# PSUM bank assignment and bank-release waits for the DFT step of a raw-semaphore GNN kernel

A Trainium2 kernel in raw Bass, reviewed for correctness before it was run.

## The reference

~~~python
import numpy as np
import jax
import jax.numpy as jnp
def _softmax(x, axis=-1):
    return jax.nn.softmax(x, axis=axis)
def _gelu(x):
    return jax.nn.gelu(x, approximate=True)
def _silu(x):
    return jax.nn.silu(x)
def _sigmoid(x):
    return jax.nn.sigmoid(x)
def _layernorm(x, axis=-1, eps=1e-5):
    m = jnp.mean(x, axis=axis, keepdims=True)
    v = jnp.var(x, axis=axis, keepdims=True)
    return (x - m) / jnp.sqrt(v + eps)
def _scatter_add(tgt, idx, src, axis=0):
    return tgt.at[idx].add(src)
def _segment_sum(src, seg, n):
    return jax.ops.segment_sum(src, seg, n)
kernel_name = 'mk_adj_preln_d2_adj_256_422be1'
def setup_inputs(seed: int = 0):
    np.random.seed(seed)
    _w = jnp.asarray
    def _rec_inputs():
        import jax
        import jax.numpy as jnp
        _gk = jax.random.key(seed)
        x = -0.0002928 + 1 * jax.random.normal(jax.random.fold_in(_gk, 1), (64, 256, 256), jnp.float32)
        _a = jax.random.bernoulli(jax.random.fold_in(_gk, 2), 0.03125, (64, 256, 256))
        _a = jnp.logical_or(_a, jnp.swapaxes(_a, -1, -2))
        _a = jnp.logical_or(_a, jnp.eye(256, dtype=bool))
        _af = _a.astype(jnp.float32)
        _af = _af * jax.random.uniform(jax.random.fold_in(_gk, 3), (64, 256, 256), jnp.float32, 0.05, 1)
        adj = _af
        return x, adj
    x, adj = _rec_inputs()
    def _L0_gnn_setup():
        import jax, jax.numpy as jnp
        import numpy as np
        B, N, DIN, DOUT = (16, 1024, 256, 256)
        key = jax.random.key(seed)
        k1, k2, k3, k4 = jax.random.split(key, 4)
        x = jax.random.normal(k1, (B, N, DIN), dtype=jnp.float32)
        adj = jax.random.uniform(k2, (B, N, N), dtype=jnp.float32)
        W = jax.random.normal(k3, (DOUT, DIN), dtype=jnp.float32) * (1.0 / np.sqrt(DIN))
        b = jax.random.normal(k4, (DOUT,), dtype=jnp.float32) * 0.01
        return {'x': x, 'adj': adj, 'W': W, 'b': b}
    _L0_gnn_all = _L0_gnn_setup()
    _L0_gnn_in = {k: v for k, v in _L0_gnn_all.items() if k in ('W', 'b', )}
    del _L0_gnn_all
    def _L1_gnn_setup():
        import jax, jax.numpy as jnp
        import numpy as np
        from jax import lax
        DIM = 256
        EPS = 1e-05
        def _bn(h, g, b, m, v):
            scale = g / jnp.sqrt(v + EPS)
            return h * scale[None, :, None] + (b - m * scale)[None, :, None]
        def _conv1d(h, w, pad):
            return lax.conv_general_dilated(h, w, window_strides=(1,), padding=[(pad, pad)], dimension_numbers=('NCH', 'OIH', 'NCH'))
        key = jax.random.key(seed)
        ks = jax.random.split(key, 16)
        bs, n, d = (16, 2048, DIM)
        s = 0.05
        return {'x': jax.random.normal(ks[0], (bs, n, d), jnp.float32), 'mask': jnp.ones((bs, n, n), jnp.float32), 'w_se': jax.random.normal(ks[1], (3, d), jnp.float32) * s, 'b_se': jnp.zeros((3,), jnp.float32), 'conv1_w': jax.random.normal(ks[2], (d, d, 1), jnp.float32) * s, 'bn1_g': jnp.ones((d,), jnp.float32), 'bn1_b': jnp.zeros((d,), jnp.float32), 'bn1_m': jnp.zeros((d,), jnp.float32), 'bn1_v': jnp.ones((d,), jnp.float32), 'conv2_w': jax.random.normal(ks[3], (d, d, 17), jnp.float32) * s, 'bn2_g': jnp.ones((d,), jnp.float32), 'bn2_b': jnp.zeros((d,), jnp.float32), 'bn2_m': jnp.zeros((d,), jnp.float32), 'bn2_v': jnp.ones((d,), jnp.float32), 'w_msg': jax.random.normal(ks[4], (d, d), jnp.float32) * s, 'b_msg': jnp.zeros((d,), jnp.float32), 'w_ih': jax.random.normal(ks[5], (3 * d, 2 * d), jnp.float32) * s, 'b_ih': jnp.zeros((3 * d,), jnp.float32), 'w_hh': jax.random.normal(ks[6], (3 * d, d), jnp.float32) * s, 'b_hh': jnp.zeros((3 * d,), jnp.float32)}
    _L1_gnn_all = _L1_gnn_setup()
    _L1_gnn_in = {k: v for k, v in _L1_gnn_all.items() if k in ('w_se', 'b_se', 'conv1_w', 'bn1_g', 'bn1_b', 'bn1_m', 'bn1_v', 'conv2_w', 'bn2_g', 'bn2_b', 'bn2_m', 'bn2_v', 'w_msg', 'b_msg', 'w_ih', 'b_ih', 'w_hh', 'b_hh', )}
    del _L1_gnn_all
    return {
        "x": x,
        "adj": adj,
        "L0_gnn_W": _L0_gnn_in["W"],
        "L0_gnn_b": _L0_gnn_in["b"],
        "L1_gnn_w_se": _L1_gnn_in["w_se"],
        "L1_gnn_b_se": _L1_gnn_in["b_se"],
        "L1_gnn_conv1_w": _L1_gnn_in["conv1_w"],
        "L1_gnn_bn1_g": _L1_gnn_in["bn1_g"],
        "L1_gnn_bn1_b": _L1_gnn_in["bn1_b"],
        "L1_gnn_bn1_m": _L1_gnn_in["bn1_m"],
        "L1_gnn_bn1_v": _L1_gnn_in["bn1_v"],
        "L1_gnn_conv2_w": _L1_gnn_in["conv2_w"],
        "L1_gnn_bn2_g": _L1_gnn_in["bn2_g"],
        "L1_gnn_bn2_b": _L1_gnn_in["bn2_b"],
        "L1_gnn_bn2_m": _L1_gnn_in["bn2_m"],
        "L1_gnn_bn2_v": _L1_gnn_in["bn2_v"],
        "L1_gnn_w_msg": _L1_gnn_in["w_msg"],
        "L1_gnn_b_msg": _L1_gnn_in["b_msg"],
        "L1_gnn_w_ih": _L1_gnn_in["w_ih"],
        "L1_gnn_b_ih": _L1_gnn_in["b_ih"],
        "L1_gnn_w_hh": _L1_gnn_in["w_hh"],
        "L1_gnn_b_hh": _L1_gnn_in["b_hh"],
    }
def reference(x, adj, L0_gnn_W, L0_gnn_b, L1_gnn_w_se, L1_gnn_b_se, L1_gnn_conv1_w, L1_gnn_bn1_g, L1_gnn_bn1_b, L1_gnn_bn1_m, L1_gnn_bn1_v, L1_gnn_conv2_w, L1_gnn_bn2_g, L1_gnn_bn2_b, L1_gnn_bn2_m, L1_gnn_bn2_v, L1_gnn_w_msg, L1_gnn_b_msg, L1_gnn_w_ih, L1_gnn_b_ih, L1_gnn_w_hh, L1_gnn_b_hh):
    import jax
    import jax.numpy as jnp
    def _L0_gnn_ref(x, adj, W, b):
        import jax, jax.numpy as jnp
        import numpy as np
        B, N, DIN, DOUT = (16, 1024, 256, 256)
        n = adj.shape[-1]
        adj_hat = adj + jnp.eye(n, dtype=adj.dtype)
        deg = jnp.sum(adj_hat, axis=-1)
        d_inv_sqrt = jnp.where(deg > 0, deg ** (-0.5), 0.0)
        norm_adj = d_inv_sqrt[:, :, None] * adj_hat * d_inv_sqrt[:, None, :]
        agg = jnp.einsum('bnm,bmf->bnf', norm_adj, x)
        out = jnp.einsum('bnf,of->bno', agg, W) + b
        return jax.nn.relu(out)
    def _L1_gnn_ref(x, mask, w_se, b_se, conv1_w, bn1_g, bn1_b, bn1_m, bn1_v, conv2_w, bn2_g, bn2_b, bn2_m, bn2_v, w_msg, b_msg, w_ih, b_ih, w_hh, b_hh):
        import jax, jax.numpy as jnp
        import numpy as np
        from jax import lax
        DIM = 256
        EPS = 1e-05
        def _bn(h, g, b, m, v):
            scale = g / jnp.sqrt(v + EPS)
            return h * scale[None, :, None] + (b - m * scale)[None, :, None]
        def _conv1d(h, w, pad):
            return lax.conv_general_dilated(h, w, window_strides=(1,), padding=[(pad, pad)], dimension_numbers=('NCH', 'OIH', 'NCH'))
        d = x.shape[-1]
        xc = jnp.transpose(x, (0, 2, 1))
        h = _bn(_conv1d(xc, conv1_w, 0), bn1_g, bn1_b, bn1_m, bn1_v)
        h = jax.nn.relu(h)
        h = _bn(_conv1d(h, conv2_w, 8), bn2_g, bn2_b, bn2_m, bn2_v)
        x_conv = jnp.transpose(jax.nn.relu(h + xc), (0, 2, 1))
        s = x @ w_se.T + b_se
        sq = jnp.sum(s * s, axis=-1)
        dist = sq[:, :, None] + sq[:, None, :] - 2.0 * jnp.einsum('bnd,bmd->bnm', s, s)
        A = jnp.exp(-dist) * mask
        msg = jax.nn.relu(x @ w_msg.T + b_msg)
        x_nmp = jnp.einsum('bnm,bmd->bnd', A, msg)
        x_in = jnp.concatenate([x_conv, x_nmp], axis=-1)
        gi = x_in @ w_ih.T + b_ih
        gh = x @ w_hh.T + b_hh
        gi_r, gi_z, gi_n = (gi[..., :d], gi[..., d:2 * d], gi[..., 2 * d:])
        gh_r, gh_z, gh_n = (gh[..., :d], gh[..., d:2 * d], gh[..., 2 * d:])
        r = jax.nn.sigmoid(gi_r + gh_r)
        z = jax.nn.sigmoid(gi_z + gh_z)
        nn_ = jnp.tanh(gi_n + r * gh_n)
        return (1.0 - z) * nn_ + z * x
    h = jnp.maximum(_layernorm(x, axis=-1), 0.0)
    x = x + _L0_gnn_ref(h, adj, L0_gnn_W, L0_gnn_b)
    h = jnp.maximum(_layernorm(x, axis=-1), 0.0)
    x = x + _L1_gnn_ref(h, adj, L1_gnn_w_se, L1_gnn_b_se, L1_gnn_conv1_w, L1_gnn_bn1_g, L1_gnn_bn1_b, L1_gnn_bn1_m, L1_gnn_bn1_v, L1_gnn_conv2_w, L1_gnn_bn2_g, L1_gnn_bn2_b, L1_gnn_bn2_m, L1_gnn_bn2_v, L1_gnn_w_msg, L1_gnn_b_msg, L1_gnn_w_ih, L1_gnn_b_ih, L1_gnn_w_hh, L1_gnn_b_hh)
    return x
_drawn_inputs = setup_inputs
def setup_inputs(seed=0):
    import zlib
    import numpy as np
    out = dict(_drawn_inputs(seed))
    spreads = {'L1_gnn_b_se': (0.0, 0.8),
     'L1_gnn_bn1_g': (1.0, 0.2),
     'L1_gnn_bn1_b': (0.0, 0.1),
     'L1_gnn_bn1_m': (0.0, 0.1),
     'L1_gnn_bn1_v': (1.0, 0.6),
     'L1_gnn_bn2_g': (1.0, 0.2),
     'L1_gnn_bn2_b': (0.0, 0.512),
     'L1_gnn_bn2_m': (0.0, 0.408),
     'L1_gnn_bn2_v': (1.0, 0.6),
     'L1_gnn_b_msg': (0.0, 0.1),
     'L1_gnn_b_ih': (0.0, 0.31),
     'L1_gnn_b_hh': (0.0, 0.404)}
    factors = {'L0_gnn_b': 8.0}
    for name, (base, spread) in spreads.items():
        noise = np.random.default_rng([zlib.crc32(name.encode()), seed]).standard_normal(out[name].shape)
        drawn = base * np.exp(spread * noise) if base else spread * noise
        out[name] = jnp.asarray(drawn.astype(out[name].dtype))
    for name, factor in factors.items():
        out[name] = (out[name] * factor).astype(out[name].dtype)
    return out
~~~

## The kernel before

This version failed with a data race:

~~~text
PsumBankConflict: PSUM bank conflict (core 0): PE WRITE(P4) and the earlier Activation READ(P4) both use PSUM bank 4, partitions 0-31, and nothing orders them: the earlier instruction is Activation instruction #1166 and engine PE is only synchronized with Activation instructions through #1162. Two engines may not access one 2048-byte PSUM bank within the same 32-partition quadrant at the same time, reads included and whether or not their bytes overlap (here partitions 0-127 on Activation and 0-127 on PE): the bank is one single-ported RAM per partition and the hardware does not arbitrate. On trn2 the NEFF runs to completion and NRT reports TRAINIUM_NC_ERROR_TYPE_PSUM_COLLISION (NRT_EXEC_COMPLETED_WITH_ERR, code 1004), a colliding read can return corrupted data and a colliding Activation or DVE write is mostly dropped; measured for every pairing of a PE write, an Activation read or write and a DVE read or write in one block, clean across quadrants and across banks. Order the two with a semaphore wait, or put them on different banks. (neuron-cc's scheduler fences such pairs, in a pass concourse does not run; Tile serializes the accesses to each PSUM bank.)
Prior Instruction I-4538 : ACT TensorCopy out=[dt.float32r@xfh_set+3088:[[6144, 128], [128, 2], [1, 16]]] in=[dt.float32@P4_set:[[512, 128], [16, 2], [32, 16]]]  update:S[xfa]++1
[cut]
~~~

Parts that the change does not touch are left out, as marked.

~~~python
from contextlib import ExitStack
import numpy as np
import concourse.bass as bass
from concourse import mybir
F32 = mybir.dt.float32
F32R = mybir.dt.float32r
ACT = mybir.ActivationFunctionType
ALU = mybir.AluOpType
AX_X = mybir.AxisListType.X
NT = 32
EPS = 1e-5
TINY = 1e-30
def dft_table():
    f = np.zeros((128, 10, 32))
    t = np.arange(128)[:, None]
    s = t - 16 * np.arange(-1, 9)[None, :] + 8
    inside = (s >= 0) & (s < NT)
    for r in range(32):
        k = r if r < 16 else (16 if r == 16 else r - 16)
        v = np.cos(2 * np.pi * k * s / NT) if r <= 16 else -np.sin(2 * np.pi * k * s / NT)
        f[:, :, r] = np.where(inside, v, 0.0)
    return np.ascontiguousarray(f.reshape(128, 320).astype(np.float32))
def idft_table():
    g = np.zeros((4, 32, 4, 16))
    s = np.arange(16) + 8
    for r in range(32):
        k = r if r < 16 else (16 if r == 16 else r - 16)
        v = np.cos(2 * np.pi * k * s / NT) if r <= 16 else -np.sin(2 * np.pi * k * s / NT)
        v = v * ((1.0 if k in (0, 16) else 2.0) / NT)
        for q in range(4):
            g[q, r, q, :] = v
# ... lines 32 to 54 left out
    return done
NAMES = """
half one ident_in col_in eye2_in w0_in b0_in tt_in w1_in se_in bm_in ft_in gt_in
consts crs diag rows normrow w1s chi clo ones
ldx0 ldx1 ldx2 ldx3 lda ldw0 ldw1 ldw2 ldw3 st0 ag0a ag0 deg0 degm rs0 dd sd sbias hd hdhi hdlo ajt raw ah ajhi ajlo agg aghi aglo
out0 u x2 sx20 sx21 st1 ag1a ag1 rs1 n1b xn xnt xt sxt xxhi xxlo s uv cm0 cm1 tcm0 tcm1 h1 sh1 mshi mslo
dist af am axhi axlo nmp nm snm wfm wfe
zero ldh0 ldh1 h1hi h1lov h1lop dft whole xfa xfl xfd wfh wflv wflp frq yoa yov sy00 sy01 sy10 sy11
lwg0 lwg1 lwg2 lwg3 lwg4 lwg5 wghi wg ly0 ly1 ly2 lxn0 lxn1 lnm0 lnm1 nmhi nmlov nmlop xnhi xnlov xnlop
idf xct xchi xclo ghn gr gin gz gn tr v w nn tz dl e oo lx20 lx21 ot osb so0 so1
""".split()
def gnn_kernel(nc, x, adj, w0t, w1mt, wset, wgt, w2r, bc, cols, ftab, gtab, ttab, eye, out):
    NB = x.shape[0]
    NP, NG = NB // 2, NB // 4
    NW = -(-256 // 7)
    x_v = x.rearrange("b (t p) c -> b p t c", p=128)
    adj_v = adj.rearrange("b (t p) m -> b p t m", p=128)
    out_v = out.rearrange("b (t p) c -> b p t c", p=128)
    x2_d = nc.dram_tensor("x2_d", (NB, 128, 512), F32, kind="Internal").ap()
    h1_d = nc.dram_tensor("h1_d", (NB, 128, 512), F32, kind="Internal").ap()
    xn_d = nc.dram_tensor("xn_d", (NP, 128, 2, 2, 256), F32, kind="Internal").ap()
    y_d = nc.dram_tensor("y_d", (NB, 16, 32, 256), F32, kind="Internal").ap()
    nm_d = nc.dram_tensor("nm_d", (NB, 128, 512), F32, kind="Internal").ap()
    with ExitStack() as ctx:
        S = {n: ctx.enter_context(nc.semaphore(n)) for n in NAMES}
        P = [ctx.enter_context(nc.psum_tensor(f"P{i}", [128, 512], F32)) for i in range(8)]
        def sb(scope, name, shape, dt=F32):
            return scope.enter_context(nc.sbuf_tensor(name, shape, dt))
        def hl(scope, name, shape):
            return [sb(scope, f"{name}{h}", shape, F32R) for h in "hl"]
        ident = sb(ctx, "ident", [128, 128])
        col = sb(ctx, "col", [128, 32])
        cold = sb(ctx, "cold", [128, 24])
        ft = hl(ctx, "ft", [128, 320])
        gt = sb(ctx, "gt", [128, 64])
        bse = col[:, 28:29]
        b2, hrz, hn_b, n_b = cold[:, 6:8], cold[:, 8:12], cold[:, 12:14], col[:, 20:22]
        filter_part = ExitStack()
        wf = sb(filter_part, "wf", [128, 32, 2, 256])
        p1 = ExitStack()
        sb(p1, "spare", [128, 8704])
        hdx = hl(p1, "hdx", [128, 2, 256])
        ajh = [sb(p1, f"ajh{i}", [128, 512], F32R) for i in range(2)]
        ajl = [sb(p1, f"ajl{i}", [128, 512], F32R) for i in range(2)]
        hd = sb(p1, "hd", [128, 2, 256])
        ah = sb(p1, "ah", [128, 512])
        xs = [sb(p1, f"x{i}", [128, 2, 256]) for i in range(4)]
        a_ = sb(p1, "a", [128, 2, 256])
        wc = [sb(p1, f"wc{i}", [119, 256]) for i in range(4)]
        eye2 = sb(p1, "eye2", [128, 512])
        tt_w = sb(p1, "tt_w", [119, 224])
        st_ft = sb(p1, "st_ft", [128, 320])
        w0 = hl(p1, "w0", [128, 2, 256])
        w1m = hl(p1, "w1m", [128, 2, 512])
        wse = hl(p1, "wse", [128, 2, 128])
        b0 = sb(p1, "b0", [128, 256])
        b1m = sb(p1, "b1m", [128, 512])
        s2 = sb(p1, "s2", [128, 256])
        half = sb(p1, "half", [128, 4])
        sm = [sb(p1, f"sm{i}", [128, 64]) for i in range(7)]
        at = [sb(p1, f"at{i}", [128, 512]) for i in range(6)]
        ag = hl(p1, "ag", [128, 512])
        x2 = [sb(p1, f"x2{i}", [128, 2, 256]) for i in range(2)]
        xn = sb(p1, "xn", [128, 2, 256])
        xt = sb(p1, "xt", [128, 512])
        xx = hl(p1, "xx", [128, 512])
        stage = ExitStack()
        st_w0 = sb(stage, "st_w0", [128, 2, 256])
        st_w1 = sb(stage, "st_w1", [128, 2, 512])
        st_se = sb(stage, "st_se", [128, 2, 128])
        ones = sb(stage, "ones", [128, 128])
        diag = sb(stage, "diag", [128, 6, 128])
        s1r = sb(stage, "s1r", [128, 256])
        stage.close()
        ms = hl(p1, "ms", [128, 2, 256])
        ax = hl(p1, "ax", [128, 512])
        nm = sb(p1, "nm", [128, 512])
        uv = sb(p1, "uv", [128, 2, 256])
        tcm = sb(p1, "tcm", [128, 2, 512])
        h1 = sb(p1, "h1", [128, 2, 256])
        af = sb(p1, "af", [128, 512])
        p1.close()
        filter_part.close()
        p2 = ExitStack()
        wfl = sb(p2, "wfl", [128, 32, 2, 256], F32R)
        h1s = [sb(p2, f"h1s{i}", [128, 512]) for i in range(2)]
        h1x = hl(p2, "h1x", [128, 512])
        whole = sb(p2, "whole", [128, 2, 2, 512])
        xf = hl(p2, "xf", [128, 2, 16, 3, 4, 16])
        wfh = sb(p2, "wfh", [128, 16, 2, 2, 256], F32R)
        yo = [sb(p2, f"yo{i}", [128, 4, 256]) for i in range(2)]
        st_last = sb(p2, "st_last", [128, 768])
        p2.close()
        yt = [sb(ctx, f"yt{i}", [128, 4, 256]) for i in range(3)]
        nms = [sb(ctx, f"nms{i}", [128, 2, 256]) for i in range(2)]
        xnf = [sb(ctx, f"xnf{i}", [128, 2, 2, 256]) for i in range(2)]
        x2l = [sb(ctx, f"x2l{i}", [128, 512]) for i in range(2)]
        xct = [sb(ctx, f"xct{i}", [128, 2, 256]) for i in range(2)]
        xnx, nmx = [], []
        for i in range(2):
            xnx.append([sb(ctx, f"xnx{h}{i}", [128, 2, 512], F32R) for h in "hl"])
            nmx.append([sb(ctx, f"nmx{h}{i}", [128, 2, 512], F32R) for h in "hl"])
        st_wg = sb(ctx, "st_wg", [128, 5, 768])
        sb(ctx, "gap", [128, 256])
        xcx = [[sb(ctx, f"xcx{h}{i}", [128, 2, 2, 256], F32R) for h in "hl"] for i in range(2)]
        oo = [sb(ctx, f"oo{i}", [128, 2, 2, 256]) for i in range(2)]
        tr = sb(ctx, "tr", [128, 512])
        tz = sb(ctx, "tz", [128, 512])
        gn = sb(ctx, "gn", [128, 512])
        nn = sb(ctx, "nn", [128, 512])
        sb(ctx, "gap2", [128, 4096])
        wg = hl(ctx, "wg", [128, 6, 768])
        raw_wg = [st_wg[:, c, :] for c in range(5)] + [st_last[:, :]]
        AJ, OUT0, NMP, WF, DIST, AG, SXN, CM1, CM0 = 0, 1, 2, 3, 3, 4, 5, 6, 7
        AHEAD, TURNS = NB + 3, NB + 9
        DFT_BANKS = ((0, 1), (0, 4), (1, 4), (6, 7))
        def dft_banks(b):
            return DFT_BANKS[b] if b < 4 else ((4, 5), (6, 7))[b % 2]
        def loaded(b, ring):
            return 16 * (b // ring + 1)
        def parts(b):
            return min(7, 256 - 7 * b)
        cut = {}
        for b in range(4):
            for h in range(2):
                cut[b, h] = len(cut)
        for g in range(NG):
            for u in range(8):
                if g and u < 2:
                    for j in (4 * g + 2 * u, 4 * g + 1 + 2 * u):
                        cut[j, 1] = len(cut)
                if g + 1 < NG and u >= 4:
                    for j in {4: (0, 1), 5: (2,), 6: (3,), 7: ()}[u]:
                        cut[4 * g + 4 + j, 0] = len(cut)
        def cuts(b, h):
            return 2 * (cut[b, h] + 1)
        def stays(b, h):
            return b < 4 or b % 4 >= 2
        def live(i, lag, n=NB):
            return 0 <= i - lag < n
        def first_sync(e, i):
            if live(i, 8):
                b = i - 8
                e.wait_ge(S["nm"], b + 1)
                e.e.dma_start(nm_d[b], nm[:, :]).then_inc(S["snm"], 16)
            if live(i, 0):
                e.wait_ge(S["x2"], i - 3)
                e.e.dma_start(xs[i % 4][:, :, :], x_v[i]).then_inc(S[f"ldx{i % 4}"], 16)
                e.wait_ge(S["ajt"], i)
                e.wait_ge(S["deg0"], i)
                e.e.dma_start(a_[:, :, :], adj_v[i]).then_inc(S["lda"], 16)
            if live(i, 6, NW):
                j = i - 6
                e.wait_ge(S["wfm"], j - 3)
                e.e.dma_start(wc[j % 4][0:17 * parts(j), :],
                              w2r[119 * j:119 * j + 17 * parts(j), :]).then_inc(S[f"ldw{j % 4}"], 16)
            if live(i, 7):
                b = i - 7
                e.wait_ge(S["h1"], b + 1)
                e.e.dma_start(h1_d[b], h1[:, :, :].rearrange("p t c -> p (t c)")).then_inc(S["sh1"], 16)
            if live(i, 4):
                b = i - 4
                e.wait_ge(S["x2"], b + 1)
                e.e.dma_start(x2_d[b], x2[b % 2][:, :, :].rearrange("p t c -> p (t c)")).then_inc(S[f"sx2{b % 2}"], 16)
            if live(i, 5):
                b = i - 5
                e.wait_ge(S["xt"], b + 1)
                e.e.dma_start(xn_d[b // 2][:, :, b % 2, :],
                              xt[:, :].rearrange("p (c t) -> p c t", c=2)).then_inc(S["sxt"], 16)
        def first_scalar(e, i):
            if live(i, 2):
                b = i - 2
                e.wait_ge(S["hd"], b + 1)
                e.wait_ge(S["agg"], b)
                e.e.copy(hdx[0][:, :, :], hd[:, :, :]).then_inc(S["hdhi"], 1)
            if live(i, 5):
                b = i - 5
                e.wait_ge(S["xt"], b + 1)
                e.wait_ge(S["cm1"], b)
                e.wait_ge(S["cm0"], b)
                e.wait_ge(S["s"], b)
                e.e.copy(xx[0][:, :], xt[:, :]).then_inc(S["xxhi"], 1)
            if live(i, 6):
                b = i - 6
                e.wait_ge(S["dist"], b + 1)
                e.wait_ge(S["axlo"], b)
                e.e.activation(af[:, :], P[DIST][:, :], ACT.Exp, scale=2.0).then_inc(S["af"], 1)
            if live(i, 1):
                b = i - 1
                e.wait_ge(S["ajt"], b + 1)
                e.wait_ge(S["am"], b - 5)
                e.e.copy(at[b % 6][:, :], P[AJ][:, :]).then_inc(S["raw"], 1)
            if live(i, 6):
                b = i - 6
                e.wait_ge(S["tcm0"], b + 1)
                e.wait_ge(S["tcm1"], b + 1)
                e.wait_ge(S["nmp"], b)
                e.e.activation(ms[0][:, :, :], tcm[:, :, 256:512], ACT.Relu).then_inc(S["mshi"], 1)
            if live(i, 4):
                b = i - 4
                m = sm[b % 7]
                e.wait_ge(S["n1b"], b + 1)
                e.wait_ge(S["xnt"], b)
                for n in range(2):
                    t = e.e.activation(xn[:, n, :], x2[b % 2][:, n, :], ACT.Relu,
                                       bias=m[:, 38 + n:39 + n], scale=m[:, 36 + n:37 + n])
                t.then_inc(S["xn"], 1)
            if live(i, 1):
                b = i - 1
                e.wait_ge(S["ah"], b + 1)
                e.wait_ge(S["agg"], b - 1)
                e.e.copy(ajh[b % 2][:, :], ah[:, :]).then_inc(S["ajhi"], 1)
            if live(i, 2):
                b = i - 2
                e.wait_ge(S["agg"], b + 1)
                e.wait_ge(S["out0"], b)
                e.e.copy(ag[0][:, :], P[AG][:, :]).then_inc(S["aghi"], 1)
            if live(i, 5):
                b = i - 5
                e.wait_ge(S["s"], b + 1)
                e.wait_ge(S["dist"], b)
                e.wait_ge(S["col_in"], 16)
                e.wait_ge(S["ones"], 1)
                e.e.activation(uv[0:32, :, :], P[SXN][0:32, 0:256].unsqueeze(1).broadcast_to((32, 2, 256)),
                               ACT.Identity, bias=bse[0:32, :])
                e.e.activation(uv[32:64, 1, :], P[SXN][32:64, 0:256], ACT.Square, bias=bse[32:64, :])
                e.e.activation(uv[64:96, 0, :], P[SXN][64:96, 0:256], ACT.Square,
                               bias=bse[64:96, :]).then_inc(S["uv"], 1)
            if live(i, 6):
                b = i - 6
                e.wait_ge(S["am"], b + 1)
                e.wait_ge(S["nmp"], b)
                e.e.copy(ax[0][:, :], af[:, :]).then_inc(S["axhi"], 1)
            if live(i, 7):
                b = i - 7
# ... lines 290 to 301 left out
            if live(i, 6):
                b = i - 6
                e.wait_ge(S["tcm0"], b + 1)
                e.wait_ge(S["tcm1"], b + 1)
                e.wait_ge(S["sh1"], 16 * b)
                e.e.activation(h1[:, :, :], tcm[:, :, 0:256], ACT.Relu).then_inc(S["h1"], 1)
# ... lines 308 to 322 left out
        def first_vector(e, i):
# ... lines 324 to 328 left out
            if live(i, 6):
# ... lines 330 to 334 left out
                e.wait_ge(S["bm_in"], 16)
                e.e.tensor_tensor(tcm[:, 0, :], P[CM0][:, :], b1m[:, :], ALU.add).then_inc(S["tcm0"], 1)
            if live(i, 5):
                b = i - 5
# ... lines 339 to 424 left out
            if live(i, 5):
# ... lines 426 to 428 left out
                e.wait_ge(S["h1"], b)
                e.e.tensor_tensor(tcm[:, 1, :], P[CM1][:, :], b1m[:, :], ALU.add).then_inc(S["tcm1"], 1)
        def first_gpsimd(e, i):
            if live(i, 4):
# ... lines 433 to 450 left out
            if live(i, 6):
                b = i - 6
                e.wait_ge(S["af"], b + 1)
                e.wait_ge(S["raw"], b + 1)
                e.e.tensor_tensor(af[:, :], af[:, :], at[b % 6][:, :], ALU.mult).then_inc(S["am"], 1)
                e.wait_ge(S["axhi"], b + 1)
                e.wait_ge(S["nmp"], b)
                e.e.tensor_tensor(ax[1][:, :], af[:, :], ax[0][:, :], ALU.subtract).then_inc(S["axlo"], 1)
            if live(i, 1):
                b = i - 1
                e.wait_ge(S["ajhi"], b + 1)
                e.wait_ge(S["agg"], b - 1)
                e.e.tensor_tensor(ajl[b % 2][:, :], ah[:, :], ajh[b % 2][:, :], ALU.subtract).then_inc(S["ajlo"], 1)
        def first_tensor(e, i):
            if live(i, 1):
                b = i - 1
                e.wait_ge(S["lda"], 16 * (b + 1))
                e.wait_ge(S["ident_in"], 16)
                e.wait_ge(S["ah"], b)
                for m in range(2):
                    for n in range(2):
                        t = e.e.transpose(P[AJ][:, m * 256 + n * 128:m * 256 + n * 128 + 128],
                                          a_[:, n, m * 128:m * 128 + 128], ident[:, :])
                t.then_inc(S["ajt"], 1)
            if live(i, 3):
                b = i - 3
                e.wait_ge(S["aghi"], b + 1)
                e.wait_ge(S["aglo"], b + 1)
                e.wait_ge(S["u"], b)
                e.wait_ge(S["clo"], 1)
                for n in range(2):
                    t = multiply(e.e, mm3([{f: h[:, f * 256 + n * 128:f * 256 + n * 128 + 128] for f in range(2)}
                                           for h in ag],
                                          [{f: h[:, f, :] for f in range(2)} for h in w0],
                                          P[OUT0][:, n * 256:n * 256 + 256], True, True, [(0, 0), (1, 1)]))
                t.then_inc(S["out0"], 1)
            if live(i, 7):
                b = i - 7
                e.wait_ge(S["mshi"], b + 1)
                e.wait_ge(S["mslo"], b + 1)
                e.wait_ge(S["axhi"], b + 1)
                e.wait_ge(S["axlo"], b + 1)
                e.wait_ge(S["nm"], b)
                for d in range(2):
                    t = multiply(e.e, mm3([{m: h[:, m, d * 128:d * 128 + 128] for m in range(2)} for h in ms],
                                          [{m: h[:, m * 256:m * 256 + 256] for m in range(2)} for h in ax],
                                          P[NMP][:, d * 256:d * 256 + 256], True, True, [(0, 0), (1, 1)]))
                t.then_inc(S["nmp"], 1)
            if live(i, 9, NW):
                j = i - 9
                n = parts(j)
                e.wait_ge(S[f"ldw{j % 4}"], loaded(j, 4))
                e.wait_ge(S["tt_in"], 16)
                e.wait_ge(S["wfe"], j)
                e.wait_ge(S["af"], i - 5)
                for c in range(2):
                    t = e.e.matmul(P[WF][:, c * 224:c * 224 + 32 * n], wc[j % 4][0:17 * n, c * 128:c * 128 + 128],
                                   tt_w[0:17 * n, 0:32 * n], start=True, stop=True, skip_group_check=True)
                t.then_inc(S["wfm"], 1)
            if live(i, 2):
                b = i - 2
                e.wait_ge(S["hdhi"], b + 1)
                e.wait_ge(S["hdlo"], b + 1)
                e.wait_ge(S["ajhi"], b + 1)
                e.wait_ge(S["ajlo"], b + 1)
                e.wait_ge(S["aglo"], b)
                for f in range(2):
                    t = multiply(e.e, mm3([{m: h[:, m, f * 128:f * 128 + 128] for m in range(2)} for h in hdx],
                                          [{m: h[b % 2][:, m * 256:m * 256 + 256] for m in range(2)}
                                           for h in (ajh, ajl)],
                                          P[AG][:, f * 256:f * 256 + 256], True, True, [(0, 0), (1, 1)]))
                t.then_inc(S["agg"], 1)
            if live(i, 5):
                b = i - 5
                e.wait_ge(S["xxhi"], b + 1)
                e.wait_ge(S["xxlo"], b + 1)
                e.wait_ge(S["clo"], 3)
                multiply(e.e, mm3([{c: h[:, c, :] for c in range(2)} for h in wse],
                                  [{c: h[:, c * 256:c * 256 + 256] for c in range(2)} for h in xx],
                                  P[SXN][:, 0:256], True, True, [(0, 0), (1, 1)])).then_inc(S["s"], 1)
                for k, n, name, freed in ((CM1, 1, "cm1", "tcm1"), (CM0, 0, "cm0", "tcm0")):
                    e.wait_ge(S[freed], b)
                    multiply(e.e, mm3([{c: h[:, c * 256 + n * 128:c * 256 + n * 128 + 128] for c in range(2)}
                                       for h in xx],
                                      [{c: h[:, c, :] for c in range(2)} for h in w1m],
                                      P[k][:, :], True, True, [(0, 0), (1, 1)])).then_inc(S[name], 1)
            if live(i, 4):
                b = i - 4
                e.wait_ge(S["xn"], b + 1)
                e.wait_ge(S["xxlo"], b)
                e.wait_ge(S["uv"], b)
                for c in range(2):
                    for n in range(2):
                        t = e.e.transpose(P[SXN][:, c * 256 + n * 128:c * 256 + n * 128 + 128],
                                          xn[:, n, c * 128:c * 128 + 128], ident[:, :])
                t.then_inc(S["xnt"], 1)
            if live(i, 5):
                b = i - 5
                e.wait_ge(S["uv"], b + 1)
                e.wait_ge(S["af"], b)
                e.wait_ge(S["wfe"], min(i - 8, NW))
                for m in range(2):
                    t = e.e.matmul(P[DIST][:, m * 256:m * 256 + 256], uv[0:96, 0, m * 128:m * 128 + 128],
                                   uv[0:96, 1, :], start=True, stop=True, skip_group_check=True)
                t.then_inc(S["dist"], 1)
        def load_h1(e, b):
            e.wait_ge(S["h1lov"], min(b - 1, 4))
            e.wait_ge(S["h1lop"], b - 5)
            e.wait_ge(S["sh1"], 16 * (b + 1))
            e.e.dma_start(h1s[b % 2][:, :], h1_d[b]).then_inc(S[f"ldh{b % 2}"], 16)
        def split_h1_hi(e, b):
            e.wait_ge(S[f"ldh{b % 2}"], loaded(b, 2))
            e.wait_ge(S["dft"], 2 * b)
            e.e.copy(h1x[0][:, :], h1s[b % 2][:, :]).then_inc(S["h1hi"], 1)
        def split_h1_lo(e, b, done):
            e.wait_ge(S["h1hi"], b + 1)
            e.wait_ge(S["dft"], 2 * b)
            e.e.tensor_tensor(h1x[1][:, :], h1s[b % 2][:, :], h1x[0][:, :], ALU.subtract).then_inc(done, 1)
        def dft(e, b):
            e.wait_ge(S["h1hi"], b + 1)
            e.wait_ge(S["h1lov"], min(b + 1, 4))
            e.wait_ge(S["h1lop"], b - 3)
            e.wait_ge(S["clo"], 4)
            for c in range(2):
                k = dft_banks(b)[c]
                for n in range(2):
                    t = multiply(e.e, mm3([{0: h[:, n * 256 + c * 128:n * 256 + c * 128 + 128]} for h in h1x],
                                          [{0: f[:, 32:320] if n == 0 else f[:, 0:288]} for f in ft],
                                          P[k][:, 0:288] if n == 0 else P[k][:, 224:512], n == 0, n == 1, [(0, 0)]))
                t.then_inc(S["dft"], 1)
        def put_aside(e, b):
            for c in range(2):
                e.wait_ge(S["dft"], 2 * b + c + 1)
                if b >= 8:
                    e.wait_ge(S["xfd"], cuts(b - 4, 1))
                e.e.copy(whole[:, b % 4, c, :], P[dft_banks(b)[c]][:, :]).then_inc(S["whole"], 1)
        def aside_count(b):
            return 2 * (2 * (b // 4 - 1) + b % 4 + 1)
        def source(b, h, c):
            src = P[dft_banks(b)[c]][:, :] if stays(b, h) else whole[:, b % 4, c, :]
            return src.rearrange("p (t q f) -> p f q t", t=16, q=2, f=16)
        def bins(h):
            return slice(1, 8) if h == 0 else slice(8, 16)
        def cut_hi(e, b, h):
            g, j, fs = b // 4, b % 4, bins(h)
            for c in range(2):
                v = source(b, h, c)
                if stays(b, h):
                    e.wait_ge(S["dft"], 2 * b + c + 1)
                else:
                    e.wait_ge(S["whole"], aside_count(b) - 1 + c)
                if g:
                    e.wait_ge(S["frq"], 8 * (g - 1) + (4 if h == 0 else 8))
                    e.wait_ge(S["xfd"], cuts(b - 4, 1))
                if h:
                    e.wait_ge(S["xfd"], 2 * cut[b, 0] + c + 1)
                t = e.e.copy(xf[0][:, c, fs, 1:3, j, :], v[:, fs])
                if h == 0:
                    t = e.e.copy(xf[0][:, c, 0, 0:3:2, j, :], v[:, 0])
                t.then_inc(S["xfa"], 1)
        def cut_lo(e, b, h):
            j, fs, n = b % 4, bins(h), 2 * cut[b, h]
            for c in range(2):
                v = source(b, h, c)
                e.wait_ge(S["xfa"], n + c + 1)
                if h == 0:
                    e.e.tensor_tensor(xf[1][:, c, 0, 0:3:2, j, :], v[:, 0], xf[0][:, c, 0, 0:3:2, j, :], ALU.subtract)
                e.e.tensor_tensor(xf[1][:, c, fs, 1:3, j, :], v[:, fs], xf[0][:, c, fs, 1:3, j, :],
                                  ALU.subtract).then_inc(S["xfl"], 1)
                e.wait_ge(S["xfl"], n + c + 1)
                e.e.tensor_scalar(xf[0][:, c, fs, 0, j, :], xf[0][:, c, fs, 2, j, :], -1.0, None, ALU.mult)
                e.e.tensor_scalar(xf[1][:, c, fs, 0, j, :], xf[1][:, c, fs, 2, j, :], -1.0, None,
                                  ALU.mult).then_inc(S["xfd"], 1)
        def on_gpsimd(f, n):
            return (16 * n + f) % 3 == 2
        def split_before(f, n, gpsimd):
            return sum(on_gpsimd(k, m) == gpsimd for k in range(f + 1) for m in range(2) if (k, m) < (f, n))
        def filter_hi(e, f):
            for n in range(2):
                e.wait_ge(S["wfe"], NW)
                e.e.copy(wfh[:, f, n, :, :], wf[:, 16 * n + f, :, :]).then_inc(S["wfh"], 1)
        def filter_lo(e, f, gpsimd):
            for n in range(2):
                if on_gpsimd(f, n) == gpsimd:
                    s = 16 * n + f
                    e.wait_ge(S["wfh"], 2 * f + n + 1)
                    e.wait_ge(S["wfe"], NW)
                    e.e.tensor_tensor(wfl[:, s, :, :], wf[:, s, :, :], wfh[:, f, n, :, :],
                                      ALU.subtract).then_inc(S["wflp" if gpsimd else "wflv"], 1)
        def freq(e, g, u):
            k = u % 4
            for j in range(4):
                e.wait_ge(S["xfa"], cuts(4 * g + j, u // 4))
                e.wait_ge(S["xfd"], cuts(4 * g + j, u // 4))
            for gpsimd, name in ((False, "wflv"), (True, "wflp")):
                e.wait_ge(S[name], split_before(2 * u + 2, 0, gpsimd))
            e.wait_ge(S["wfh"], 4 * u + 4)
            e.wait_ge(S["zero"], 1)
            n = 8 * g + u - 4
            e.wait_ge(S["yov" if u % 2 else "yoa"], n // 2 + 1)
            e.wait_ge(S["nm"], NB)
            e.wait_ge(S["af"], NB)
            for f in (2 * u, 2 * u + 1):
                o = P[k][:, f % 2 * 256:f % 2 * 256 + 256]
                for c in range(2):
                    for n, s in ((0, 1), (1, 0)) if f else ((0, 0), (1, 1)):
                        t = multiply(e.e, mm3([{0: h[:, c, f, s:s + 2, :, :].rearrange("p q b t -> p (q b t)")}
                                               for h in xf],
                                              [{0: wfh[:, f, n, c, :]}, {0: wfl[:, 16 * n + f, c, :]}],
                                              o, c == 0 and n == 0, c == 1 and n == 1, [(0, 0)]))
            t.then_inc(S["frq"], 1)
        def stored(n):
            return 16 * (n // 2 + 1)
        def freq_out(e, g, u):
            n = 4 * g + u // 2
            dst = yo[n % 2][:, 2 * (u % 2):2 * (u % 2) + 2, :].rearrange("p f o -> p (f o)")
            e.wait_ge(S["frq"], 8 * g + u + 1)
            if n >= 2:
                e.wait_ge(S[f"sy{n % 2}0"], stored(n - 2))
                e.wait_ge(S[f"sy{n % 2}1"], stored(n - 2))
            if u % 2:
                e.e.tensor_copy(dst, P[u % 4][:, :]).then_inc(S["yov"], 1)
            else:
                e.e.copy(dst, P[u % 4][:, :]).then_inc(S["yoa"], 1)
        def freq_store(e, g, u):
            n = 4 * g + u // 2
            e.wait_ge(S["yoa"], n + 1)
            e.wait_ge(S["yov"], n + 1)
            for q in range(2):
                by_q = y_d[4 * g:4 * g + 4].rearrange("b t (q f) o -> q (b t) f o", q=2)[q]
                e.e.dma_start(by_q[:, 2 * u - 2:2 * u + 2, :],
                              yo[n % 2][64 * q:64 * q + 64, :, :]).then_inc(S[f"sy{n % 2}{q}"], 16)
        def load_wg(e, c):
            e.wait_ge(S["dft"], 2 * NB)
            e.wait_ge(S["xfd"], cuts(NB - 1, 1))
            e.e.dma_start(raw_wg[c], wgt.rearrange("(k p) n -> k p n", p=128)[c]).then_inc(S[f"lwg{c}"], 16)
        def load_y(e, b):
            g = b // 4
            e.wait_ge(S["frq"], 8 * NG - 3)
# ... lines 690 to 774 left out
        HN, R, IN, Z = 0, 1, 2, 3
# ... lines 776 to 852 left out
        def early_steps_done(e):
            for name in ("agg", "hdlo", "ajlo", "ah", "deg0", "ajt", "out0", "x2"):
                e.wait_ge(S[name], NB)
            e.wait_ge(S["wfe"], NW)
        def middle_steps_done(e):
            for name in ("cm0", "cm1", "s", "tcm0", "tcm1", "u", "out0"):
                e.wait_ge(S[name], NB)
        def first_stage_done(e):
            for name in ("nm", "nmp", "axlo", "axhi", "h1", "mslo", "cm0", "cm1", "s", "xxlo"):
                e.wait_ge(S[name], NB)
            for name in ("sx20", "sx21"):
                e.wait_ge(S[name], 16 * (NB // 2))
            for name in ("sxt", "sh1", "snm"):
                e.wait_ge(S[name], 16 * NB)
        block = ctx.enter_context(nc.Block())
        @block.sync
        def _(sync):
# ... lines 870 to 895 left out
            for g in range(NG):
                for u in range(8):
                    if g + 1 < NG and 2 <= u < 6 and 4 * g + u + 5 < NB:
                        load_h1(e, 4 * g + u + 5)
                    if g + 1 == NG and u == 2:
# ... lines 901 to 917 left out
            for p in range(NP):
                b = 2 * p
                if p + 1 < NP:
# ... lines 921 to 923 left out
                    if p == 0:
                        load_y(e, 3)
                    if b + 4 < NB:
                        load_y(e, b + 4)
                if p:
# ... lines 929 to 931 left out
                    load_x2(e, b + 1)
                if b + 5 < NB:
                    load_y(e, b + 5)
            store_out(e, NB - 2)
            store_out(e, NB - 1)
            for n in range(2):
                e.wait_ge(S[f"so{n}"], 16 * (NB // 2))
        @block.scalar
        def _(scalar):
# ... lines 941 to 976 left out
            for g in range(NG):
                b = 4 * g + 4
                for u in range(8):
# ... lines 980 to 985 left out
                    if g + 1 < NG:
                        if 2 <= u < 6 and b + u - 1 < NB:
                            split_h1_hi(e, b + u - 1)
                        if 2 <= u < 4:
# ... lines 990 to 995 left out
                        if u == 6:
                            cut_hi(e, b + 3, 0)
                    else:
                        if u == 5:
                            for c in range(6):
# ... lines 1001 to 1010 left out
            for p in range(NP):
                b, more = 2 * p, p + 1 < NP
                gates_scalar(e, p, 0, lambda: None)
                if more:
# ... lines 1015 to 1017 left out
                    branch_scalar(e, b + 2)
                gates_scalar(e, p, 1, lambda: branch_scalar(e, b + 3) if more else None)
        @block.vector
        def _(vector):
# ... lines 1022 to 1080 left out
            for g in range(NG):
                b = 4 * g + 4
                for u in range(8):
# ... lines 1084 to 1089 left out
                    if g + 1 < NG:
# ... lines 1091 to 1095 left out
                        if u == 6:
                            cut_lo(e, b + 3, 0)
                    else:
                        if u == 5:
                            for c in range(6):
# ... lines 1101 to 1110 left out
            for p in range(NP):
# ... lines 1112 to 1115 left out
                if p:
                    out_vector(e, b - 2)
                    out_vector(e, b - 1)
                gates_vector(e, p, 1, lambda: branch_vector(e, b + 3) if more else None)
            out_vector(e, NB - 2)
            out_vector(e, NB - 1)
        @block.gpsimd
        def _(gpsimd):
# ... lines 1124 to 1146 left out
            for g in range(NG):
                b = 4 * g + 4
                for u in range(8):
                    if g == 0 and u < 6:
                        filter_lo(e, 2 * u + 4, True)
                        filter_lo(e, 2 * u + 5, True)
                    if g + 1 < NG and 2 <= u < 6 and b + u - 1 < NB:
                        split_h1_lo(e, b + u - 1, S["h1lop"])
            e.wait_ge(S["frq"], 8 * NG)
# ... lines 1156 to 1160 left out
        def _(tensor):
# ... lines 1162 to 1187 left out
            for p in range(NP):
# ... lines 1189 to 1192 left out
                if p:
                    out_tensor(e, b - 2)
                    out_tensor(e, b - 1)
                gates_tensor(e, p, 1, lambda: idft(e, b + 3) if more else None)
            out_tensor(e, NB - 2)
            out_tensor(e, NB - 1)
def kernel(**inputs):
    import concourse.bacc as bacc
# ... lines 1201 to 1229 left out
    args = [nc.dram_tensor(n, v.shape, mybir.dt.from_np(v.dtype), kind="ExternalInput").ap()
            for n, v in arrays.items()]
    out = nc.dram_tensor("out", a["x"].shape, F32, kind="ExternalOutput").ap()
# ... lines 1233 to 1236 left out
~~~

## The change

The DFT step runs while the first stage is still draining, so its outputs must land in PSUM banks whose earlier readers have finished. The change gives the first four batches the bank pairs (0,1), (4,0), (1,3) and (6,7). It also makes `dft` wait, before it writes, on the semaphore that shows each bank's last reader is done: `xfd` for banks that are cut in place, `whole` for banks that are put aside, and `af`, `tcm0` and `tcm1` for banks inherited from the first stage. The remaining pipeline stays as it was.

~~~diff
--- before.py
+++ after.py
@@ -166,9 +166,9 @@
         wg = hl(ctx, "wg", [128, 6, 768])
         raw_wg = [st_wg[:, c, :] for c in range(5)] + [st_last[:, :]]
         AJ, OUT0, NMP, WF, DIST, AG, SXN, CM1, CM0 = 0, 1, 2, 3, 3, 4, 5, 6, 7
         AHEAD, TURNS = NB + 3, NB + 9
-        DFT_BANKS = ((0, 1), (0, 4), (1, 4), (6, 7))
+        DFT_BANKS = ((0, 1), (4, 0), (1, 3), (6, 7))
         def dft_banks(b):
             return DFT_BANKS[b] if b < 4 else ((4, 5), (6, 7))[b % 2]
         def loaded(b, ring):
             return 16 * (b // ring + 1)
@@ -570,8 +570,18 @@
             e.wait_ge(S["h1hi"], b + 1)
             e.wait_ge(S["h1lov"], min(b + 1, 4))
             e.wait_ge(S["h1lop"], b - 3)
             e.wait_ge(S["clo"], 4)
+            if b in (1, 2):
+                e.wait_ge(S["xfd"], cuts(0, 1))
+                e.wait_ge(S["af"], NB if b == 2 else 0)
+            elif b == 3:
+                e.wait_ge(S["tcm0"], NB)
+                e.wait_ge(S["tcm1"], NB)
+            elif b % 4 < 2:
+                e.wait_ge(S["xfd"], cuts(b - 2 if b >= 8 else 3, 1))
+            else:
+                e.wait_ge(S["whole"], aside_count(b - 2))
             for c in range(2):
                 k = dft_banks(b)[c]
                 for n in range(2):
                     t = multiply(e.e, mm3([{0: h[:, n * 256 + c * 128:n * 256 + c * 128 + 128]} for h in h1x],
~~~

## The check

The check is the build for the chip, then a run in the instruction-level simulator with its race detector on. The run must end, and the outputs must be finite and agree with the reference within bounds. The ways it can end:

A. it passes
B. a data race: two accesses to the same memory (SBUF, PSUM or DRAM) that nothing orders, a PSUM bank conflict among them
C. a semaphore race: a wait that different increments can meet, or an increment or clear that is not ordered with a wait and can change what the wait sees
D. deadlock or hang: instructions wait on each other for ever, whether the build finds the cycle, the simulator stops, or the run times out
E. NaN or inf turns up in an output or on the way
F. wrong values: finite, but they differ from the reference by more than the check allows
G. a read of memory that was never written or still holds another tile's data, or an access out of bounds
H. the build refuses the kernel: no space, an operand or instruction that the hardware rules do not allow, or a check of the builder such as low-precision accumulation
I. the chip stops the program with an error

## The review, before the run

**Earlier fault.** Batch 1 used bank 4 for c=1, and `cut_hi(1,0)` on ScalarE read it. Batch 2 then wrote bank 4 with only the `h1hi`/`h1lov` waits. The PSUM page says a PE write and a ScalarE read of one bank and quadrant collide whatever bytes they touch. Every bank handover therefore needs an ordering.

**Batches 0 to 3, new pairs.**
- `cut` numbers (0,0) to (3,1) as 0 to 7, so `cuts(0,1)` is 4 and `cuts(3,1)` is 16. `cut_lo` raises `xfd` once per c, so the totals match.
- Batch 1, bank 4 (AG): its readers are `aghi` and `aglo`. PE already waited for both at NB in the last `out0`.
- Batch 1, bank 0: the last readers are the cuts of batch 0, covered by `xfd >= 4`. Each `cut_lo` waits on `xfa`, so `xfd` also covers the ScalarE reads.
- Batch 2, bank 1: read by the cuts of batch 0, covered by the same wait.
- Batch 2, bank 3 (DIST and WF): the last Exp read is covered by `af >= NB`. The WF evacuation is covered because the late `dist` steps wait `min(i - 8, NW)`, which reaches NW = 37 at turn 45.
- Batch 3, banks 6 and 7: VectorE `tcm1` and `tcm0` are the last readers, and both are awaited at NB.

**Batches 4 and later.**
- Batches 4 and 5 wait `xfd >= 16`, so banks 4, 6 and 7 are free. Bank 5 (SXN) was read by `uv`, by the step that makes `xt` and by VectorE's `xxlo`. PE met these through `dist` (`uv`) and `s` (`xxhi` after `xt`, and `xxlo`).
- Batch 6 waits `whole >= aside_count(4)` = 2 and batch 7 waits for 4. Batches 4 and 5 are read from PSUM only by `put_aside`, because `stays` is false for them.
- Batch 8 waits `cuts(6,1)` = 30 and batch 9 waits `cuts(7,1)` = 32. Batch 10 waits `whole >= 6`. The pattern repeats for every group.

**freq against the new banks.** `freq(0,u)` for u < 4 writes banks 0 to 3 and waits only for the h=0 cuts. `cuts(3,0)` is 14, which includes (2,1) at 12. Bank 3 of batch 2 is therefore fully read before `freq(0,3)` starts it. Bank 2 is covered by `nm >= NB`.

**Deadlock.**
- `dft(1)` needs cut (0,1). The old version also rewrote bank 0 in `dft(1)`, and the tool reported nothing there before `dft(2)`. That indicates the cuts of batch 0 already came before `dft(1)`.
- `dft(2)` needs the last `af`, which needs `dist` of batch NB-1 (PE turn NB+4) and `axlo >= NB-1`. The latter needs `nmp >= NB-2`, also turn NB+4. `AHEAD = NB + 3` suggests `dft(2)` runs at turn NB+5, which is late enough.
- `dft(3)` needs `tcm0` of batch NB-1, VectorE turn NB+5, which depends on PE turn NB+4.
- In the group loop, `split_h1_hi(b + u - 1)` at u = 2 to 5 fits `dft(b + u - 2)` at the same u. The h=1 cuts happen at u = 0 and 1, and `put_aside` at u = 2 and 3. Each new wait then points backwards.

**Semaphores.** `xfd`, `af`, `whole`, `tcm0` and `tcm1` each rise on one engine and are never cleared in the code shown. A wait of 0 is in line with existing calls such as `i - 3`, which go negative.

**Buffers and numerics.** `xf`, `whole` and `h1x` keep their `frq`, `xfd` and `dft` guards. The accumulation over columns 224 to 288 is untouched: the n=0 group starts the bank, and the n=1 group adds on the overlap and overwrites the cleared columns. No arithmetic changes.

**Least trust.** The tensor body that places the `dft` calls is not shown, so the position of `dft(2)` relative to the last `dist` is inferred. Code after `dft(2)` was also not reached by the previous run, so an older race there could still surface.

A 0.62, B 0.18, C 0.03, D 0.09, E 0.01, F 0.04, G 0.01, H 0.01, I 0.01

Forecast: A

## The result

The version deadlocked.

~~~text
DeadlockException: Deadlock detected!
simulate(): machine quiescent with 36 timeline(s) still parked — deadlock:
  core 0 I-10235: parked on SemWait { wait: SyncWait { sync_type: semaphore, id: 190, ant_name: Some("h1hi"), wait_mode: sem_ge_imm, wait_value: Some(2), wait_reg: None }, receive_overhead_ns: 11 }
  core 0 I-14877: parked on SemWait { wait: SyncWait { sync_type: semaphore, id: 178, ant_name: Some("af"), wait_mode: sem_ge_imm, wait_value: Some(63), wait_reg: None }, receive_overhead_ns: 8 }
  core 0 I-20845: parked on DeviceAcquire { device: Engine { engine: PE, component: WAIT_STAGE }, role: OTHER, parts: DeviceParts { mask: 65535, mode: 0 } }
  core 0 I-20845: parked on SemWait { wait: SyncWait { sync_type: semaphore, id: 197, ant_name: Some("xfd"), wait_mode: sem_ge_imm, wait_value: Some(16), wait_reg: None }, receive_overhead_ns: 29 }
  core 0 I-20846: parked on DeviceAcquire { device: Engine { engine: PE, component: WAIT_STAGE }, role: OTHER, parts: DeviceParts { mask: 65535, mode: 0 } }
  core 0 I-20847: parked on DeviceAcquire { device: Engine { engine: PE, component: WAIT_STAGE }, role: OTHER, parts: DeviceParts { mask: 65535, mode: 0 } }
  core 0 I-20848: parked on DeviceAcquire { device: Engine { engine: PE, component: WAIT_STAGE }, role: OTHER, parts: DeviceParts { mask: 65535, mode: 0 } }
  core 0 I-20849: parked on DeviceAcquire { device: Engine { engine: PE, component: WAIT_STAGE }, role: OTHER, parts: DeviceParts { mask: 65535, mode: 0 } }
  core 0 I-20850: parked on DeviceAcquire { device: Engine { engine: PE, component: WAIT_STAGE }, role: OTHER, parts: DeviceParts { mask: 65535, mode: 0 } }
  core 0 I-20851: parked on DeviceAcquire { device: Engine { engine: PE, component: WAIT_STAGE }, role: OTHER, parts: DeviceParts { mask: 65535, mode: 0 } }
  core 0 I-20852: parked on DeviceAcquire { device: Engine { engine: PE, component: WAIT_STAGE }, role: OTHER, parts: DeviceParts { mask: 65535, mode: 0 } }
  core 0 I-4502: parked on SemWait { wait: SyncWait { sync_type: semaphore, id: 193, ant_name: Some("dft"), wait_mode: sem_ge_imm, wait_value: Some(2), wait_reg: None }, receive_overhead_ns: 8 }
  core 0 I-4503: parked on DeviceAcquire { device: Engine {
~~~

## The repair

A later version passed the same check. Against the failing version:

~~~diff
--- before.py
+++ after.py
@@ -565,19 +565,22 @@
         def split_h1_lo(e, b, done):
             e.wait_ge(S["h1hi"], b + 1)
             e.wait_ge(S["dft"], 2 * b)
             e.e.tensor_tensor(h1x[1][:, :], h1s[b % 2][:, :], h1x[0][:, :], ALU.subtract).then_inc(done, 1)
         def dft(e, b):
             e.wait_ge(S["h1hi"], b + 1)
             e.wait_ge(S["h1lov"], min(b + 1, 4))
             e.wait_ge(S["h1lop"], b - 3)
             e.wait_ge(S["clo"], 4)
-            if b in (1, 2):
+            if b == 0:
+                e.wait_ge(S["ah"], NB)
+                e.wait_ge(S["u"], NB)
+            elif b in (1, 2):
                 e.wait_ge(S["xfd"], cuts(0, 1))
                 e.wait_ge(S["af"], NB if b == 2 else 0)
             elif b == 3:
                 e.wait_ge(S["tcm0"], NB)
                 e.wait_ge(S["tcm1"], NB)
             elif b % 4 < 2:
                 e.wait_ge(S["xfd"], cuts(b - 2 if b >= 8 else 3, 1))
             else:
                 e.wait_ge(S["whole"], aside_count(b - 2))
~~~

## Why

**The fault.** The new branch chain in `dft` has no case for batch 0.
- `if b in (1, 2):` does not take b = 0, and neither does `elif b == 3:`.
- `elif b % 4 < 2:` does, since 0 % 4 is 0. It is the branch for batches 4, 5, 8, 9 and so on.
- For b = 0, `e.wait_ge(S["xfd"], cuts(b - 2 if b >= 8 else 3, 1))` becomes a wait for `cuts(3, 1)`. `cut[3, 1]` is 7, so the value is 2 * (7 + 1) = 16.

**Why 16 cannot come.** In the code shown, `xfd` rises only in `cut_lo`, which first waits for `xfa`, and `xfa` rises only in `cut_hi`, which for batches 0 to 3 first waits `S["dft"], 2 * b + c + 1`. So even the first `xfd` increment needs `dft >= 1`.

No other batch can raise `dft` before batch 0. `dft(1)` waits `h1hi >= 2`. That increment comes from `split_h1_hi(1)`, which waits `dft >= 2`. Later batches need still higher counts. `dft(0)` must therefore come first, and it waits for the 16th `xfd`, the end of batch 3's cuts. These depend on its own matmuls, which stand below the wait in the same function. The order of calls in the tensor body does not matter to this.

**The message.** The parked entries fit.
- PE instruction I-20845 waits for `xfd` 16, and the following PE instructions queue behind it.
- I-4502 waits for `dft` 2, which matches the wait of `split_h1_hi(1)`. So `dft(0)` has not finished, and the PE's wait is that of `dft(0)`, not of `dft(4)` or `dft(5)`.
- I-10235 waits for `h1hi` 2. This matches `split_h1_lo(1)`, which follows the hi half.
- I-14877 waits for `af` 63. This matches GpSimd's `am` step for batch 62, whose wait is `b + 1`. ScalarE raises `af` in batch order and is itself parked, so the 63rd increment lies behind its `dft` wait. That is a consequence, not a cause.

**The repair.** `if b == 0:` at the head of the chain, with the old first test turned into `elif`, takes batch 0 out of the `xfd` branch. The circular wait is gone, not hidden, because batch 0 has no earlier cuts to wait for.

The two waits inside, `S["ah"]` and `S["u"]` at NB, are not what ends the deadlock. They order `dft(0)` behind first-stage uses of the banks it takes over: the PE already waits on `ah` before it rewrites AJ (bank 0) and on `u` before it rewrites OUT0 (bank 1). They may add nothing new. The PE waits for `ajhi`, whose copy waits for `ah`. In the version before the change, `dft(0)` also wrote banks 0 and 1 without these waits, and the conflict reported there was on bank 4.

The new `DFT_BANKS` entries and the waits that the chain gives batches 1 and up are unchanged in the passing version, so they are not the fault.

**Not settled.** Whether an empty branch for b = 0 would pass as well is not run. The parked list is cut off, so some of its 36 entries cannot be assigned.

## On a chip

The kernel would hang on a chip too, because the PE waits for increments that depend on its own later matmuls. This rests on the code; the Trainium skill's page "Debugging Trainium Hangs" lists an unsatisfiable set of semaphore waits as a cause of kernel hangs.

## The review in hindsight

The paragraph headed "Batches 0 to 3, new pairs" has bullets for batches 1, 2 and 3 and none for batch 0. Then comes "Batches 4 and 5 wait `xfd >= 16`, so banks 4, 6 and 7 are free." The value 16 was computed correctly, but the branch was read as if it held only batches from 4 up. Nobody put b = 0 through `elif b % 4 < 2:`. The `else 3` in the wait under that test also covers every b below 8 that reaches it, 0 included.

The deadlock part started at `dft(1)` and ended with "Each new wait then points backwards." For b = 0 the wait points forward to batch 3. The chain was in the printed diff and the functions that raise `xfd` and `dft` in the printed kernel; listing the branch taken by b = 0 to 7 would have shown it before any run.

The places given least trust were the position of `dft(2)` against the last `dist` and the code after `dft(2)`. The waits of `dft(2)` are the same in the passing version.

## What to carry to other kernels

When a change adds a chain of branches keyed on a loop index, write down the branch taken by every start-up index, index 0 included, and by every index of the first steady period. A modulo test meant for the steady state can also catch start-up trips that no earlier test takes. For each new wait, name the instruction that makes the last needed increment, and check that it does not depend on any instruction that the waiting engine issues after the wait.
